# A change to a kernel

A Trainium2 kernel in Tile for eight cores. Each change is traced through the code before it is run; then its result is given, and at the end why.

## The inputs

From the reference program:

~~~python
kernel_name = 'mk_sandwich_d1_jaxref_r8_326368'
~~~

The reference program's inputs, by name, type and shape, before any split over the cores:

~~~text
L0_attn_x: bfloat16 [2, 512, 256]
L0_attn_Wqkv: bfloat16 [768, 256]
L0_attn_bqkv: bfloat16 [768]
L0_attn_Wout: bfloat16 [256, 256]
L0_attn_bout: bfloat16 [256]
L0_ffn_router_w: bfloat16 [8, 256]
L0_ffn_w_gate_up: bfloat16 [8, 256, 1024]
L0_ffn_w_down: bfloat16 [8, 512, 256]
L0_ffn_shared_gate_up: bfloat16 [256, 1024]
L0_ffn_shared_down: bfloat16 [512, 256]
~~~

## The kernel

This version passes the check below.

~~~python
import numpy as np
import ml_dtypes
import concourse.bass as bass
import concourse.tile as tile
from concourse import mybir
from concourse.libnrt import (
    PhysicalAddress,
    get_dma_mask_from_physical,
    logical_to_physical_core_id,
)
F32 = mybir.dt.float32
F16 = mybir.dt.float16
BF16 = mybir.dt.bfloat16
ALU = mybir.AluOpType
ACT = mybir.ActivationFunctionType
AX = mybir.AxisListType
EPS = 1e-5
CAP = 64
NEG = -1.0e30
def input_shard_spec():
    return {"L0_attn_x": ("core_a", None, None)}
def _consts():
    i = np.arange(32)[:, None]
    p = np.arange(128)[None, :]
    m = np.stack([np.where(p > 4 * i + j, NEG, 0.0) for j in range(4)])
    mask = np.tile(m, (1, 4, 1)).astype(ml_dtypes.bfloat16)
    i32 = np.tile(np.eye(32), (4, 1)).astype(ml_dtypes.bfloat16)
    par = np.zeros((128, 2), np.float32)
    par[(np.arange(128) // 16) % 2 == 0, 0] = 0.25
    par[(np.arange(128) // 16) % 2 == 1, 1] = 0.25
    return mask, i32, par
def kernel(tc: tile.TileContext, ins: dict, outs: list) -> None:
    nc = tc.nc
    V, S, G, T = nc.vector, nc.scalar, nc.gpsimd, nc.tensor
    x = ins["L0_attn_x"]
    wqkv, bqkv = ins["L0_attn_Wqkv"], ins["L0_attn_bqkv"]
    wout, bout = ins["L0_attn_Wout"], ins["L0_attn_bout"]
    rw = ins["L0_ffn_router_w"]
    wgu, wdn = ins["L0_ffn_w_gate_up"], ins["L0_ffn_w_down"]
    sgu, sdn = ins["L0_ffn_shared_gate_up"], ins["L0_ffn_shared_down"]
    out = outs[0]
    mask_np, i32_np, par_np = _consts()
    mask_d = nc.inline_tensor(mask_np, name="cmask")
    i32_d = nc.inline_tensor(i32_np, name="ci32")
    par_d = nc.inline_tensor(par_np, name="cpar")
    pid = nc.partition_id()
    j = pid % 4
    with (
        tc.sbuf_pool(name="sb", bufs=1) as sb,
        tc.psum_pool(name="ps", bufs=8) as pp,
    ):
        def sbt(shape, dt, name):
            return sb.tile(shape, dt, name=name)
        def pst(shape, dt, name):
            return pp.tile(shape, dt, name=name, tag="ps")
        recv = sbt([128, 8, 256], BF16, "recv")
        G.memset(recv[:].rearrange("p a b -> p (a b)").bitcast(F32), 0.0)
        with tc.collective(
            replica_groups=[list(range(8))], shared_outs=[recv[:]], sems=1
        ) as cc:
            (rsem,) = cc.sems
            xa = sbt([128, 4, 256], BF16, "xa")
            nc.sync.dma_start(out=xa[:], in_=x[0].rearrange("(m p) d -> p m d", p=128))
            wq = sbt([128, 6, 256], BF16, "wq")
            nc.scalar.dma_start(out=wq[:], in_=wqkv[:, :].rearrange("(b p) h -> p b h", p=128))
            mask = sbt([128, 128], BF16, "mask")
            nc.sync.dma_start(out=mask[:], in_=mask_d[bass.ds(j, 1), :, :].rearrange("a p f -> (a p) f"))
            i32 = sbt([128, 32], BF16, "i32")
            nc.scalar.dma_start(out=i32[:], in_=i32_d[:, :])
            par = sbt([128, 2], F32, "par")
            nc.scalar.dma_start(out=par[:], in_=par_d[:, :])
            bq = sbt([128, 6], BF16, "bq")
            nc.scalar.dma_start(out=bq[:], in_=bqkv[:].rearrange("(b p) -> p b", p=128))
            wo = sbt([128, 2, 256], BF16, "wo")
            nc.sync.dma_start(out=wo[:], in_=wout[:, :].rearrange("(b p) h -> p b h", p=128))
            xq = sbt([128, 1, 256], BF16, "xq")
            nc.sync.dma_start(
                out=xq[:],
                in_=x[0].rearrange("(i q) d -> i q d", q=4)[:, bass.ds(j, 1), :],
            )
            bo = sbt([128, 256], BF16, "bo")
            V.memset(bo[:], 0.0)
            nc.sync.dma_start(out=bo[0:1, :], in_=bout[:].rearrange("(a d) -> a d", a=1))
            rwt = sbt([8, 256], BF16, "rwt")
            nc.sync.dma_start(out=rwt[:], in_=rw[:, :])
            sg_w = sbt([128, 2, 1024], BF16, "sg_w")
            nc.sync.dma_start(out=sg_w[:], in_=sgu[:, :].rearrange("(k p) f -> p k f", p=128))
            sd_w = sbt([128, 4, 256], BF16, "sd_w")
            nc.sync.dma_start(out=sd_w[:], in_=sdn[:, :].rearrange("(k p) f -> p k f", p=128))
            eg_w, ed_w = [], []
            for e in range(8):
                g_ = sbt([128, 2, 1024], BF16, f"eg{e}")
                nc.sync.dma_start(out=g_[:], in_=wgu[e].rearrange("(k p) f -> p k f", p=128))
                d_ = sbt([128, 4, 256], BF16, f"ed{e}")
                nc.sync.dma_start(out=d_[:], in_=wdn[e].rearrange("(k p) f -> p k f", p=128))
                eg_w.append(g_)
                ed_w.append(d_)
            epsc = sbt([128, 1], F32, "epsc")
            V.memset(epsc[:], EPS)
            idb = sbt([128, 128], BF16, "idb")
            G.memset(idb[:], 1.0)
            G.affine_select(out=idb[:], in_=idb[:], pattern=[[1, 128]], compare_op=ALU.is_equal,
                            fill=0.0, base=0, channel_multiplier=-1)
            idh = sbt([128, 128], F16, "idh")
            V.tensor_copy(out=idh[:], in_=idb[:])
            ones0 = sbt([128, 128], BF16, "ones0")
            V.memset(ones0[:], 0.0)
            V.memset(ones0[0:1, :], 1.0)
            tri = sbt([128, 128], BF16, "tri")
            G.memset(tri[:], 1.0)
            G.affine_select(out=tri[:], in_=tri[:], pattern=[[1, 128]], compare_op=ALU.is_ge,
                            fill=0.0, base=0, channel_multiplier=-1)
            iot = sbt([128, 8 * CAP], F16, "iot")
            G.iota(iot[:], pattern=[[1, 8 * CAP]], base=0, channel_multiplier=0,
                   allow_small_or_imprecise_dtypes=True)
            ebase = sbt([128, 8], F32, "ebase")
            G.iota(ebase[:], pattern=[[CAP, 8]], base=-1, channel_multiplier=0,
                   allow_small_or_imprecise_dtypes=True)
            pT = [sbt([128, 16, 128], BF16, f"pT{m}") for m in range(4)]
            for m in range(1, 4):
                G.memset(pT[m][:, :, 0:32 * m], 0.0)
            vt = sbt([128, 4, 16, 17], F16, "vt")
            V.memset(vt[:, :, :, 16:17], 1.0)
            st = sbt([128, 4, 6], F32, "st")
            mv = sbt([128, 4, 2], F32, "mv")
            for m in range(4):
                V.bn_stats(out=st[:, m, :], in_=xa[:, m, :])
                V.bn_aggr(out=mv[:, m, :], in_=st[:, m, :])
            rs = sbt([128, 4], F32, "rs")
            def rstd(dst, var, name):
                lnv = sbt(list(dst.shape), F32, name)
                S.activation(out=lnv[:], in_=var, func=ACT.Ln, bias=epsc[:], scale=1.0)
                S.activation(out=dst, in_=lnv[:], func=ACT.Exp, scale=-0.5)
            rstd(rs[:], mv[:, :, 1], "lnv1")
            xn = sbt([128, 4, 256], F16, "xn")
            for m in range(4):
                V.tensor_scalar(out=xn[:, m, :], in0=xa[:, m, :], scalar1=mv[:, m, 0:1],
                                scalar2=rs[:, m:m + 1], op0=ALU.subtract, op1=ALU.mult)
            wT = sbt([128, 2, 768], BF16, "wT")
            for k in range(2):
                p = pst([128, 768], BF16, "pw")
                for b in range(6):
                    T.transpose(out=p[:, b * 128:(b + 1) * 128], in_=wq[:, b, k * 128:(k + 1) * 128],
                                identity=idb[:])
                (V.tensor_copy if k == 0 else S.copy)(out=wT[:, k, :], in_=p[:])
            xT = sbt([128, 2, 512], F16, "xT")
            for k in range(2):
                p = pst([128, 512], F16, "px")
                for m in range(4):
                    T.transpose(out=p[:, m * 128:(m + 1) * 128], in_=xn[:, m, k * 128:(k + 1) * 128],
                                identity=idh[:])
                (V.tensor_copy if k == 0 else S.copy)(out=xT[:, k, :], in_=p[:])
            jp = j
            qp = pst([128, 2, 128], F32, "qp")
            for hb in range(2):
                for k in range(2):
                    T.matmul(out=qp[:, hb, :], lhsT=wT[:, k, hb * 128:(hb + 1) * 128],
                             rhs=xT[:, k, bass.DynSlice(jp, 128, 4)], start=(k == 0), stop=(k == 1))
            q2 = sbt([128, 2, 2, 128], F16, "q2")
            bqs = sbt([128, 2, 2], F32, "bqs")
            for hb in range(2):
                V.tensor_scalar(out=bqs[:, hb, :], in0=par[:], scalar1=bq[:, hb:hb + 1], scalar2=None, op0=ALU.mult)
            for hb in range(2):
                for c in range(2):
                    if c == 0:
                        V.tensor_scalar(out=q2[:, hb, c, :], in0=qp[:, hb, :], scalar1=par[:, c:c + 1],
                                        scalar2=bqs[:, hb, c:c + 1], op0=ALU.mult, op1=ALU.add)
                    else:
                        S.activation(out=q2[:, hb, c, :], in_=qp[:, hb, :], func=ACT.Identity,
                                     bias=bqs[:, hb, c:c + 1], scale=par[:, c:c + 1])
            kT = sbt([128, 2, 512], F16, "kT")
            for hb in range(2):
                p = pst([128, 512], F32, "pk")
                for k in range(2):
                    T.matmul(out=p[:], lhsT=wT[:, k, 256 + hb * 128:256 + (hb + 1) * 128],
                             rhs=xT[:, k, :], start=(k == 0), stop=(k == 1))
                if hb == 0:
                    V.tensor_scalar(out=kT[:, hb, :], in0=p[:], scalar1=bq[:, 2 + hb:3 + hb], scalar2=None, op0=ALU.add)
                else:
                    S.activation(out=kT[:, hb, :], in_=p[:], func=ACT.Identity, bias=bq[:, 2 + hb:3 + hb])
            for mm in range(2):
                p = pst([128, 2, 256], F32, "pv")
                for m2 in range(2):
                    m = mm * 2 + m2
                    for k in range(2):
                        T.matmul(out=p[:, m2, :], lhsT=xT[:, k, m * 128:(m + 1) * 128],
                                 rhs=wT[:, k, 512:768], start=(k == 0), stop=(k == 1))
                for m2 in range(2):
                    V.tensor_copy(
                        out=vt[:, mm * 2 + m2, :, 0:16],
                        in_=p[:, m2, :].rearrange("p (h d) -> p h d", h=16))
            op = pst([128, 16, 17], F32, "op")
            for m in range(4):
                nq = 128 - 32 * m
                for g in range(4):
                    r = slice(32 * g, 32 * g + 32)
                    sp = pst([128, 2, 2, nq], F32, "sp")
                    for hb in range(2):
                        T.matmul(out=sp[:, hb, :, :], lhsT=kT[r, hb, m * 128:(m + 1) * 128],
                                 rhs=q2[r, hb, :, 32 * m:128], start=(hb == 0), stop=False,
                                 skip_group_check=True)
                    T.matmul(out=sp[:, :, :, 0:32].rearrange("p a b c -> p (a b) c"), lhsT=mask[r, :],
                             rhs=i32[r, :].unsqueeze(1).broadcast_to([32, 4, 32]), start=False, stop=True,
                             skip_group_check=True)
                    dst = pT[m][:].rearrange("p (a g c) q -> p a g c q", a=2, g=4)[:, :, g, :, 32 * m:128]
                    S.activation(out=dst, in_=sp[:], func=ACT.Exp)
                for h in range(16):
                    T.matmul(out=op[:, h, :], lhsT=pT[m][:, h, :], rhs=vt[:, m, h, :],
                             start=(m == 0 and h == 0), stop=(m == 3), skip_group_check=True)
            rc = sbt([128, 16], F32, "rc")
            V.reciprocal(out=rc[:], in_=op[:, :, 16])
            on = sbt([128, 16, 16], F16, "on")
            V.tensor_tensor(out=on[:], in0=op[:, :, 0:16], in1=rc[:].unsqueeze(2).broadcast_to([128, 16, 16]), op=ALU.mult)
            oT = sbt([128, 2, 128], F16, "oT")
            p = pst([128, 2, 128], F16, "po")
            for k in range(2):
                T.transpose(out=p[:, k, :], in_=on[:].rearrange("p h d -> p (h d)")[:, k * 128:(k + 1) * 128], identity=idh[:])
            V.tensor_scalar(out=oT[:, 0, :], in0=p[:, 0, :], scalar1=bq[:, 4:5], scalar2=None, op0=ALU.add)
            S.activation(out=oT[:, 1, :], in_=p[:, 1, :], func=ACT.Identity, bias=bq[:, 5:6])
            woT = sbt([128, 2, 256], BF16, "woT")
            p = pst([128, 2, 256], BF16, "pwo")
            for k in range(2):
                for b in range(2):
                    T.transpose(out=p[:, k, b * 128:(b + 1) * 128], in_=wo[:, b, k * 128:(k + 1) * 128], identity=idb[:])
            V.tensor_copy(out=woT[:], in_=p[:])
            rT = sbt([128, 2, 8], BF16, "rT")
            p = pst([128, 2, 8], BF16, "prw")
            for k in range(2):
                T.transpose(out=p[:, k, :], in_=rwt[:, k * 128:(k + 1) * 128], identity=idb[0:8, 0:8])
            V.tensor_copy(out=rT[:], in_=p[:])
            ap = pst([128, 256], F32, "ap")
            T.matmul(out=ap[:], lhsT=ones0[:], rhs=bo[:], start=True, stop=False)
            for k in range(2):
                T.matmul(out=ap[:], lhsT=oT[:, k, :], rhs=woT[:, k, :], start=False, stop=(k == 1))
            def stats(src, name):
                s_ = sbt([128, 6], F32, name + "s")
                V.bn_stats(out=s_[:], in_=src)
                m_ = sbt([128, 2], F32, name + "m")
                V.bn_aggr(out=m_[:], in_=s_[:])
                r_ = sbt([128, 1], F32, name + "r")
                rstd(r_[:], m_[:, 1:2], name + "l")
                return m_, r_
            m2, r2 = stats(ap[:], "ln2")
            y1 = sbt([128, 256], F32, "y1")
            V.scalar_tensor_tensor(out=y1[:], in0=ap[:], scalar=r2[:], in1=xq[:, 0, :], op0=ALU.mult, op1=ALU.add)
            m3, r3 = stats(y1[:], "ln3")
            hn = sbt([128, 256], F16, "hn")
            V.tensor_scalar(out=hn[:], in0=y1[:], scalar1=m3[:, 0:1], scalar2=r3[:], op0=ALU.subtract, op1=ALU.mult)
            c1 = sbt([128, 1], F32, "c1")
            V.tensor_tensor(out=c1[:], in0=m2[:, 0:1], in1=r2[:], op=ALU.mult)
            y = sbt([128, 256], F32, "y")
            V.tensor_scalar(out=y[:], in0=y1[:], scalar1=c1[:], scalar2=None, op0=ALU.subtract)
            hT = sbt([128, 2, 128], F16, "hT")
            p = pst([128, 2, 128], F16, "ph")
            for k in range(2):
                T.transpose(out=p[:, k, :], in_=hn[:, k * 128:(k + 1) * 128], identity=idh[:])
            V.tensor_copy(out=hT[:], in_=p[:])
            lp = pst([128, 8], F32, "lp")
            for k in range(2):
                T.matmul(out=lp[:], lhsT=hT[:, k, :], rhs=rT[:, k, :], start=(k == 0), stop=(k == 1))
            mx = sbt([128, 1], F32, "mx")
            V.reduce_max(out=mx[:], in_=lp[:], axis=AX.X)
            oh = sbt([128, 8], BF16, "oh")
            V.tensor_scalar(out=oh[:], in0=lp[:], scalar1=mx[:], scalar2=None, op0=ALU.is_equal)
            ge = sbt([128, 1], F32, "ge")
            S.activation(out=ge[:], in_=mx[:], func=ACT.Exp, scale=-1.0)
            ga = sbt([128, 1], F32, "ga")
            V.tensor_scalar(out=ga[:], in0=ge[:], scalar1=1.0, scalar2=None, op0=ALU.add)
            V.reciprocal(out=ga[:], in_=ga[:])
            cp = pst([128, 8], F32, "cp")
            T.matmul(out=cp[:], lhsT=tri[:], rhs=oh[:], start=True, stop=True)
            ps1 = sbt([128, 8], F32, "ps1")
            V.tensor_tensor(out=ps1[:], in0=cp[:], in1=ebase[:], op=ALU.add)
            ps2 = sbt([128, 8], F32, "ps2")
            pos = sbt([128, 1], F32, "pos")
            V.scalar_tensor_tensor(out=ps2[:], in0=ps1[:], scalar=1.0, in1=oh[:], op0=ALU.mult, op1=ALU.mult, accum_out=pos[:])
            P0 = sbt([128, 8 * CAP], F16, "P0")
            V.tensor_scalar(out=P0[:], in0=iot[:], scalar1=pos[:], scalar2=None, op0=ALU.is_equal)
            xs = sbt([128, 256], F16, "xs")
            V.tensor_scalar(out=xs[:], in0=hn[:], scalar1=ga[:], scalar2=None, op0=ALU.mult)
            xsT = sbt([128, 2, 8 * CAP], F16, "xsT")
            for k in range(2):
                p = pst([128, 512], F32, "pxs")
                T.matmul(out=p[:], lhsT=xs[:, k * 128:(k + 1) * 128], rhs=P0[:], start=True, stop=True)
                (V.tensor_copy if k == 0 else S.copy)(out=xsT[:, k, :], in_=p[:])
            PT = sbt([128, 4, 128], F16, "PT")
            p = pst([128, 4, 128], F16, "ppt")
            for b in range(4):
                T.transpose(out=p[:, b, :], in_=P0[:, b * 128:(b + 1) * 128], identity=idh[:])
            V.tensor_copy(out=PT[:], in_=p[:])
            fp = pst([128, 256], F32, "fp")
            gp = pst([128, 4, 128], F32, "gp")
            up = pst([128, 4, 128], F32, "up")
            for fb in range(8):
                for k in range(2):
                    T.matmul(out=(gp if fb < 4 else up)[:, fb % 4, :], lhsT=sg_w[:, k, fb * 128:(fb + 1) * 128],
                             rhs=hT[:, k, :], start=(k == 0), stop=(k == 1))
            sgs = sbt([128, 4, 128], BF16, "sgs")
            S.activation(out=sgs[:], in_=gp[:], func=ACT.Silu)
            hs = sbt([128, 4, 128], BF16, "hs")
            V.tensor_tensor(out=hs[:], in0=sgs[:], in1=up[:], op=ALU.mult)
            for k in range(4):
                T.matmul(out=fp[:], lhsT=hs[:, k, :], rhs=sd_w[:, k, :], start=(k == 0), stop=False)
            for pr in range(4):
                dp = pst([128, 256], F32, "dp")
                for ee in range(2):
                    e = pr * 2 + ee
                    gu = pst([128, 8, CAP], F32, "gu")
                    for fb in range(8):
                        for k in range(2):
                            T.matmul(out=gu[:, fb, :], lhsT=eg_w[e][:, k, fb * 128:(fb + 1) * 128],
                                     rhs=xsT[:, k, e * CAP:(e + 1) * CAP], start=(k == 0), stop=(k == 1))
                    sg = sbt([128, 4, CAP], BF16, f"sg{e}")
                    S.activation(out=sg[:], in_=gu[:, 0:4, :], func=ACT.Silu)
                    hh = sbt([128, 4, CAP], BF16, f"hh{e}")
                    V.tensor_tensor(out=hh[:], in0=sg[:], in1=gu[:, 4:8, :], op=ALU.mult)
                    for k in range(4):
                        T.matmul(out=dp[64 * ee:64 * ee + 64, :], lhsT=hh[:, k, :], rhs=ed_w[e][:, k, :],
                                 start=(k == 0), stop=(k == 3))
                ob = sbt([128, 256], BF16, f"ob{pr}")
                V.tensor_copy(out=ob[:], in_=dp[:])
                T.matmul(out=fp[:], lhsT=PT[:, pr, :], rhs=ob[:], start=False, stop=(pr == 3))
            m4, r4 = stats(fp[:], "ln4")
            fn = sbt([128, 256], F32, "fn")
            V.tensor_scalar(out=fn[:], in0=fp[:], scalar1=m4[:, 0:1], scalar2=r4[:], op0=ALU.subtract, op1=ALU.mult)
            mine = sbt([128, 256], BF16, "mine")
            V.tensor_tensor(out=mine[:], in0=fn[:], in1=y[:], op=ALU.add)
            for arm in tc.SwitchCoreId([mybir.EngineType.Pool], n=128):
                me = arm.logical % 8
                l0 = arm.logical - me
                phys0 = logical_to_physical_core_id(l0, arm.node_id_4)
                if me == 0:
                    tot = 0
                    for r in range(1, 8):
                        ph = logical_to_physical_core_id(l0 + r, arm.node_id_4)
                        tot += bin(get_dma_mask_from_physical(ph, phys0)).count("1")
                    cc.wait_entry_barrier(synchronizes=[recv[:]])
                    cc.wait_inc(rsem, tot, acquire=[recv[:]])
                else:
                    pa = PhysicalAddress.from_phys(phys0)
                    cc.remote_dma(
                        recv[:, me, :], mine[:], remote_sem=rsem, pid=pa.pnc, routing_id=pa.rid,
                        dma_engine_mask=get_dma_mask_from_physical(arm.pa.phys, phys0),
                    )
            ov = out.rearrange("b (i q) d -> i b q d", q=4)
            nc.scalar.dma_start(out=ov[:, 0, 0, :], in_=mine[:])
            nc.sync.dma_start(out=ov[:, 0, 1:4, :], in_=recv[:, 1:4, :])
            nc.scalar.dma_start(out=ov[:, 1, :, :], in_=recv[:, 4:8, :])
~~~

## The check

Each version is built for the chip and then run in the instruction-level simulator with its race detector on. The run must end, and the outputs must be finite and agree with the reference within bounds. A version can fail by a data race, a semaphore race, a deadlock, NaN or inf, wrong values, a read of memory that it has not written, or a refusal by the build. The simulator fills memory that was never written with NaN and refuses most reads of bytes that still belong to an earlier tile. Tile gives a tile its slot at its first write; tiles of one tag take their slots in the order in which the code first writes them, while other ready work may be reordered; a deadlock over slots is found when the kernel is built.

## Change 1, to the kernel above

~~~diff
--- before.py
+++ after.py
@@ -24,11 +24,12 @@
     p = np.arange(128)[None, :]
     m = np.stack([np.where(p > 4 * i + j, NEG, 0.0) for j in range(4)])
     mask = np.tile(m, (1, 4, 1)).astype(ml_dtypes.bfloat16)
-    i32 = np.tile(np.eye(32), (4, 1)).astype(ml_dtypes.bfloat16)
-    par = np.zeros((128, 2), np.float32)
-    par[(np.arange(128) // 16) % 2 == 0, 0] = 0.25
-    par[(np.arange(128) // 16) % 2 == 1, 1] = 0.25
-    return mask, i32, par
+    cst = np.zeros((128, 162), np.float32)
+    cst[:, 0:128] = np.triu(np.ones((128, 128)))
+    cst[:, 128:160] = np.tile(np.eye(32), (4, 1))
+    cst[:, 160] = 0.25 * ((np.arange(128) // 16) % 2 == 0)
+    cst[:, 161] = 0.25 * ((np.arange(128) // 16) % 2 == 1)
+    return mask, cst.astype(ml_dtypes.bfloat16)
 def kernel(tc: tile.TileContext, ins: dict, outs: list) -> None:
     nc = tc.nc
     V, S, G, T = nc.vector, nc.scalar, nc.gpsimd, nc.tensor
@@ -39,50 +40,54 @@
     wgu, wdn = ins["L0_ffn_w_gate_up"], ins["L0_ffn_w_down"]
     sgu, sdn = ins["L0_ffn_shared_gate_up"], ins["L0_ffn_shared_down"]
     out = outs[0]
-    mask_np, i32_np, par_np = _consts()
+    mask_np, cst_np = _consts()
     mask_d = nc.inline_tensor(mask_np, name="cmask")
-    i32_d = nc.inline_tensor(i32_np, name="ci32")
-    par_d = nc.inline_tensor(par_np, name="cpar")
+    cst_d = nc.inline_tensor(cst_np, name="ccst")
     pid = nc.partition_id()
     j = pid % 4
     with (
         tc.sbuf_pool(name="sb", bufs=1) as sb,
-        tc.psum_pool(name="ps", bufs=8) as pp,
+        tc.psum_pool(name="ps", bufs=7) as pp,
+        tc.psum_pool(name="pacc", bufs=1) as pacc,
     ):
         def sbt(shape, dt, name):
             return sb.tile(shape, dt, name=name)
         def pst(shape, dt, name):
             return pp.tile(shape, dt, name=name, tag="ps")
         recv = sbt([128, 8, 256], BF16, "recv")
-        G.memset(recv[:].rearrange("p a b -> p (a b)").bitcast(F32), 0.0)
-        with tc.collective(
-            replica_groups=[list(range(8))], shared_outs=[recv[:]], sems=1
-        ) as cc:
+        V.memset(recv[:].rearrange("p a b -> p (a b)").bitcast(F32), 0.0)
+        idb = sbt([128, 128], BF16, "idb")
+        V.memset(idb[:], 1.0)
+        G.affine_select(out=idb[:], in_=idb[:], pattern=[[1, 128]], compare_op=ALU.is_equal,
+                        fill=0.0, base=0, channel_multiplier=-1)
+        with (
+            tc.collective(replica_groups=[list(range(8))], shared_outs=[recv[:]], sems=1) as cc,
+            tc.manual_schedule(engines={mybir.EngineType.PE, mybir.EngineType.SP, mybir.EngineType.Activation}),
+        ):
             (rsem,) = cc.sems
             xa = sbt([128, 4, 256], BF16, "xa")
-            nc.sync.dma_start(out=xa[:], in_=x[0].rearrange("(m p) d -> p m d", p=128))
+            S.dma_start(out=xa[:], in_=x[0].rearrange("(m p) d -> p m d", p=128))
             wq = sbt([128, 6, 256], BF16, "wq")
-            nc.scalar.dma_start(out=wq[:], in_=wqkv[:, :].rearrange("(b p) h -> p b h", p=128))
-            mask = sbt([128, 128], BF16, "mask")
-            nc.sync.dma_start(out=mask[:], in_=mask_d[bass.ds(j, 1), :, :].rearrange("a p f -> (a p) f"))
-            i32 = sbt([128, 32], BF16, "i32")
-            nc.scalar.dma_start(out=i32[:], in_=i32_d[:, :])
-            par = sbt([128, 2], F32, "par")
-            nc.scalar.dma_start(out=par[:], in_=par_d[:, :])
-            bq = sbt([128, 6], BF16, "bq")
-            nc.scalar.dma_start(out=bq[:], in_=bqkv[:].rearrange("(b p) -> p b", p=128))
-            wo = sbt([128, 2, 256], BF16, "wo")
-            nc.sync.dma_start(out=wo[:], in_=wout[:, :].rearrange("(b p) h -> p b h", p=128))
+            S.dma_start(out=wq[:], in_=wqkv[:, :].rearrange("(b p) h -> p b h", p=128))
             xq = sbt([128, 1, 256], BF16, "xq")
             nc.sync.dma_start(
                 out=xq[:],
                 in_=x[0].rearrange("(i q) d -> i q d", q=4)[:, bass.ds(j, 1), :],
             )
+            mask = sbt([128, 128], BF16, "mask")
+            nc.sync.dma_start(out=mask[:], in_=mask_d[bass.ds(j, 1), :, :].rearrange("a p f -> (a p) f"))
+            cst = sbt([128, 162], BF16, "cst")
+            S.dma_start(out=cst[:], in_=cst_d[:, :])
+            tri, i32 = cst[:, 0:128], cst[:, 128:160]
+            brow = sbt([8, 256], BF16, "brow")
+            S.dma_start(out=brow[0:6, 0:128], in_=bqkv[:].rearrange("(b p) -> b p", p=128))
+            wo = sbt([128, 2, 256], BF16, "wo")
+            S.dma_start(out=wo[:], in_=wout[:, :].rearrange("(b p) h -> p b h", p=128))
+            rwt = sbt([8, 256], BF16, "rwt")
+            S.dma_start(out=rwt[:], in_=rw[:, :])
             bo = sbt([128, 256], BF16, "bo")
             V.memset(bo[:], 0.0)
-            nc.sync.dma_start(out=bo[0:1, :], in_=bout[:].rearrange("(a d) -> a d", a=1))
-            rwt = sbt([8, 256], BF16, "rwt")
-            nc.sync.dma_start(out=rwt[:], in_=rw[:, :])
+            S.dma_start(out=bo[0:1, :], in_=bout[:].rearrange("(a d) -> a d", a=1))
             sg_w = sbt([128, 2, 1024], BF16, "sg_w")
             nc.sync.dma_start(out=sg_w[:], in_=sgu[:, :].rearrange("(k p) f -> p k f", p=128))
             sd_w = sbt([128, 4, 256], BF16, "sd_w")
@@ -95,108 +100,105 @@
                 nc.sync.dma_start(out=d_[:], in_=wdn[e].rearrange("(k p) f -> p k f", p=128))
                 eg_w.append(g_)
                 ed_w.append(d_)
-            epsc = sbt([128, 1], F32, "epsc")
-            V.memset(epsc[:], EPS)
-            idb = sbt([128, 128], BF16, "idb")
-            G.memset(idb[:], 1.0)
-            G.affine_select(out=idb[:], in_=idb[:], pattern=[[1, 128]], compare_op=ALU.is_equal,
-                            fill=0.0, base=0, channel_multiplier=-1)
+            pT = [sbt([128, 16, 128], BF16, f"pT{m}") for m in range(4)]
+            V.memset(pT[3][:, :, 0:96], 0.0)
+            G.memset(pT[1][:, :, 0:32], 0.0)
+            G.memset(pT[2][:, :, 0:64], 0.0)
             idh = sbt([128, 128], F16, "idh")
             V.tensor_copy(out=idh[:], in_=idb[:])
-            ones0 = sbt([128, 128], BF16, "ones0")
-            V.memset(ones0[:], 0.0)
-            V.memset(ones0[0:1, :], 1.0)
-            tri = sbt([128, 128], BF16, "tri")
-            G.memset(tri[:], 1.0)
-            G.affine_select(out=tri[:], in_=tri[:], pattern=[[1, 128]], compare_op=ALU.is_ge,
-                            fill=0.0, base=0, channel_multiplier=-1)
+            vt = sbt([128, 4, 16, 17], F16, "vt")
+            V.memset(vt[:, :, :, 16:17], 1.0)
+            onesb = sbt([128, 128], BF16, "onesb")
+            V.memset(onesb[:], 0.0)
+            V.memset(onesb[0:1, :], 1.0)
+            onesh = sbt([128, 128], F16, "onesh")
+            V.tensor_copy(out=onesh[:], in_=onesb[:])
+            erow = sbt([128, 8], F16, "erow")
+            G.iota(erow[:], pattern=[[CAP, 8]], base=-1, channel_multiplier=0,
+                   allow_small_or_imprecise_dtypes=True)
             iot = sbt([128, 8 * CAP], F16, "iot")
             G.iota(iot[:], pattern=[[1, 8 * CAP]], base=0, channel_multiplier=0,
                    allow_small_or_imprecise_dtypes=True)
-            ebase = sbt([128, 8], F32, "ebase")
-            G.iota(ebase[:], pattern=[[CAP, 8]], base=-1, channel_multiplier=0,
-                   allow_small_or_imprecise_dtypes=True)
-            pT = [sbt([128, 16, 128], BF16, f"pT{m}") for m in range(4)]
-            for m in range(1, 4):
-                G.memset(pT[m][:, :, 0:32 * m], 0.0)
-            vt = sbt([128, 4, 16, 17], F16, "vt")
-            V.memset(vt[:, :, :, 16:17], 1.0)
-            st = sbt([128, 4, 6], F32, "st")
-            mv = sbt([128, 4, 2], F32, "mv")
-            for m in range(4):
-                V.bn_stats(out=st[:, m, :], in_=xa[:, m, :])
-                V.bn_aggr(out=mv[:, m, :], in_=st[:, m, :])
-            rs = sbt([128, 4], F32, "rs")
-            def rstd(dst, var, name):
-                lnv = sbt(list(dst.shape), F32, name)
-                S.activation(out=lnv[:], in_=var, func=ACT.Ln, bias=epsc[:], scale=1.0)
-                S.activation(out=dst, in_=lnv[:], func=ACT.Exp, scale=-0.5)
-            rstd(rs[:], mv[:, :, 1], "lnv1")
-            xn = sbt([128, 4, 256], F16, "xn")
-            for m in range(4):
-                V.tensor_scalar(out=xn[:, m, :], in0=xa[:, m, :], scalar1=mv[:, m, 0:1],
-                                scalar2=rs[:, m:m + 1], op0=ALU.subtract, op1=ALU.mult)
+            def stats(src, name):
+                s_ = sbt([128, 6], F32, name + "s")
+                V.bn_stats(out=s_[:], in_=src)
+                m_ = sbt([128, 2], F32, name + "m")
+                V.bn_aggr(out=m_[:], in_=s_[:])
+                r_ = sbt([128, 1], F32, name + "r")
+                G.tensor_scalar(out=r_[:], in0=m_[:, 1:2], scalar1=EPS, scalar2=-0.5, op0=ALU.add, op1=ALU.pow)
+                return m_, r_
+            S.activation(out=onesh[0:1, 0:1], in_=onesb[0:1, 0:1], func=ACT.Exp, scale=0.0)
+            par = sbt([128, 2], F32, "par")
+            V.tensor_copy(out=par[:], in_=cst[:, 160:162])
             wT = sbt([128, 2, 768], BF16, "wT")
-            for k in range(2):
-                p = pst([128, 768], BF16, "pw")
-                for b in range(6):
-                    T.transpose(out=p[:, b * 128:(b + 1) * 128], in_=wq[:, b, k * 128:(k + 1) * 128],
-                                identity=idb[:])
-                (V.tensor_copy if k == 0 else S.copy)(out=wT[:, k, :], in_=p[:])
-            xT = sbt([128, 2, 512], F16, "xT")
-            for k in range(2):
-                p = pst([128, 512], F16, "px")
-                for m in range(4):
-                    T.transpose(out=p[:, m * 128:(m + 1) * 128], in_=xn[:, m, k * 128:(k + 1) * 128],
-                                identity=idh[:])
-                (V.tensor_copy if k == 0 else S.copy)(out=xT[:, k, :], in_=p[:])
-            jp = j
+            def w_part(lo, hi):
+                for k in range(2):
+                    p = pst([128, (hi - lo) * 128], BF16, f"pw{lo}")
+                    for b in range(lo, hi):
+                        T.transpose(out=p[:, (b - lo) * 128:(b - lo + 1) * 128],
+                                    in_=wq[:, b, k * 128:(k + 1) * 128], identity=idb[:])
+                    S.copy(out=wT[:, k, lo * 128:hi * 128], in_=p[:])
+            xnb, mvb = [], []
+            xsrc = [xa[:, 0, :], xq[:, 0, :], xa[:, 1, :], xa[:, 2, :], xa[:, 3, :]]
+            for t in range(5):
+                mvb.append(stats(xsrc[t], f"l1{t}"))
+            for t in range(5):
+                xn_ = sbt([128, 256], F16, f"xn{t}")
+                V.tensor_scalar(out=xn_[:], in0=xsrc[t], scalar1=mvb[t][0][:, 0:1], scalar2=mvb[t][1][:],
+                                op0=ALU.subtract, op1=ALU.mult)
+                xnb.append(xn_)
+            def x_T(t, eng):
+                o = sbt([128, 2, 128], F16, f"xT{t}")
+                p = pst([128, 2, 128], F16, "px")
+                for k in range(2):
+                    T.transpose(out=p[:, k, :], in_=xnb[t][:, k * 128:(k + 1) * 128], identity=idh[:])
+                eng(out=o[:], in_=p[:])
+                return o
+            kT = [sbt([128, 2, 128], F16, f"kT{m}") for m in range(4)]
+            def k_proj(m, xt, eng):
+                p = pst([128, 2, 128], F32, "pk")
+                for hb in range(2):
+                    for k in range(2):
+                        T.matmul(out=p[:, hb, :], lhsT=wT[:, k, 256 + hb * 128:256 + (hb + 1) * 128],
+                                 rhs=xt[:, k, :], start=(k == 0), stop=(k == 1))
+                eng(out=kT[m][:], in_=p[:])
+            def v_proj(m, xt, eng):
+                p = pst([128, 256], F32, "pv")
+                for k in range(2):
+                    T.matmul(out=p[:], lhsT=xt[:, k, :], rhs=wT[:, k, 512:768], start=(k == 0), stop=(k == 1))
+                eng(out=vt[:, m, :, 0:16], in_=p[:].rearrange("p (h d) -> p h d", h=16))
+            bT = sbt([128, 8], F32, "bT")
+            p = pst([128, 8], BF16, "pb")
+            T.transpose(out=p[:, 0:6], in_=brow[0:6, 0:128], identity=idb[0:6, 0:6])
+            V.tensor_copy(out=bT[:, 0:6], in_=p[:, 0:6])
+            bvb = sbt([128, 2], BF16, "bvb")
+            V.tensor_copy(out=bvb[:], in_=bT[:, 4:6])
+            bqs = sbt([128, 2, 2], F32, "bqs")
+            for hb in range(2):
+                V.tensor_scalar(out=bqs[:, hb, :], in0=par[:], scalar1=bT[:, hb:hb + 1], scalar2=None, op0=ALU.mult)
+            w_part(0, 4)
+            xT0 = x_T(0, V.tensor_copy)
+            k_proj(0, xT0, V.tensor_copy)
+            xTq = x_T(1, S.copy)
             qp = pst([128, 2, 128], F32, "qp")
             for hb in range(2):
                 for k in range(2):
                     T.matmul(out=qp[:, hb, :], lhsT=wT[:, k, hb * 128:(hb + 1) * 128],
-                             rhs=xT[:, k, bass.DynSlice(jp, 128, 4)], start=(k == 0), stop=(k == 1))
+                             rhs=xTq[:, k, :], start=(k == 0), stop=(k == 1))
             q2 = sbt([128, 2, 2, 128], F16, "q2")
-            bqs = sbt([128, 2, 2], F32, "bqs")
             for hb in range(2):
-                V.tensor_scalar(out=bqs[:, hb, :], in0=par[:], scalar1=bq[:, hb:hb + 1], scalar2=None, op0=ALU.mult)
-            for hb in range(2):
-                for c in range(2):
-                    if c == 0:
-                        V.tensor_scalar(out=q2[:, hb, c, :], in0=qp[:, hb, :], scalar1=par[:, c:c + 1],
-                                        scalar2=bqs[:, hb, c:c + 1], op0=ALU.mult, op1=ALU.add)
-                    else:
-                        S.activation(out=q2[:, hb, c, :], in_=qp[:, hb, :], func=ACT.Identity,
-                                     bias=bqs[:, hb, c:c + 1], scale=par[:, c:c + 1])
-            kT = sbt([128, 2, 512], F16, "kT")
-            for hb in range(2):
-                p = pst([128, 512], F32, "pk")
-                for k in range(2):
-                    T.matmul(out=p[:], lhsT=wT[:, k, 256 + hb * 128:256 + (hb + 1) * 128],
-                             rhs=xT[:, k, :], start=(k == 0), stop=(k == 1))
-                if hb == 0:
-                    V.tensor_scalar(out=kT[:, hb, :], in0=p[:], scalar1=bq[:, 2 + hb:3 + hb], scalar2=None, op0=ALU.add)
-                else:
-                    S.activation(out=kT[:, hb, :], in_=p[:], func=ACT.Identity, bias=bq[:, 2 + hb:3 + hb])
-            for mm in range(2):
-                p = pst([128, 2, 256], F32, "pv")
-                for m2 in range(2):
-                    m = mm * 2 + m2
-                    for k in range(2):
-                        T.matmul(out=p[:, m2, :], lhsT=xT[:, k, m * 128:(m + 1) * 128],
-                                 rhs=wT[:, k, 512:768], start=(k == 0), stop=(k == 1))
-                for m2 in range(2):
-                    V.tensor_copy(
-                        out=vt[:, mm * 2 + m2, :, 0:16],
-                        in_=p[:, m2, :].rearrange("p (h d) -> p h d", h=16))
-            op = pst([128, 16, 17], F32, "op")
-            for m in range(4):
+                V.tensor_scalar(out=q2[:, hb, 0, :], in0=qp[:, hb, :], scalar1=par[:, 0:1],
+                                scalar2=bqs[:, hb, 0:1], op0=ALU.mult, op1=ALU.add)
+                S.activation(out=q2[:, hb, 1, :], in_=qp[:, hb, :], func=ACT.Identity,
+                             bias=bqs[:, hb, 1:2], scale=par[:, 1:2])
+            op = pacc.tile([128, 16, 17], F32, name="op", tag="acc")
+            def scores(m):
                 nq = 128 - 32 * m
                 for g in range(4):
                     r = slice(32 * g, 32 * g + 32)
                     sp = pst([128, 2, 2, nq], F32, "sp")
                     for hb in range(2):
-                        T.matmul(out=sp[:, hb, :, :], lhsT=kT[r, hb, m * 128:(m + 1) * 128],
+                        T.matmul(out=sp[:, hb, :, :], lhsT=kT[m][r, hb, :],
                                  rhs=q2[r, hb, :, 32 * m:128], start=(hb == 0), stop=False,
                                  skip_group_check=True)
                     T.matmul(out=sp[:, :, :, 0:32].rearrange("p a b c -> p (a b) c"), lhsT=mask[r, :],
@@ -204,19 +206,30 @@
                              skip_group_check=True)
                     dst = pT[m][:].rearrange("p (a g c) q -> p a g c q", a=2, g=4)[:, :, g, :, 32 * m:128]
                     S.activation(out=dst, in_=sp[:], func=ACT.Exp)
-                for h in range(16):
-                    T.matmul(out=op[:, h, :], lhsT=pT[m][:, h, :], rhs=vt[:, m, h, :],
-                             start=(m == 0 and h == 0), stop=(m == 3), skip_group_check=True)
-            rc = sbt([128, 16], F32, "rc")
-            V.reciprocal(out=rc[:], in_=op[:, :, 16])
-            on = sbt([128, 16, 16], F16, "on")
-            V.tensor_tensor(out=on[:], in0=op[:, :, 0:16], in1=rc[:].unsqueeze(2).broadcast_to([128, 16, 16]), op=ALU.mult)
-            oT = sbt([128, 2, 128], F16, "oT")
-            p = pst([128, 2, 128], F16, "po")
-            for k in range(2):
-                T.transpose(out=p[:, k, :], in_=on[:].rearrange("p h d -> p (h d)")[:, k * 128:(k + 1) * 128], identity=idh[:])
-            V.tensor_scalar(out=oT[:, 0, :], in0=p[:, 0, :], scalar1=bq[:, 4:5], scalar2=None, op0=ALU.add)
-            S.activation(out=oT[:, 1, :], in_=p[:, 1, :], func=ACT.Identity, bias=bq[:, 5:6])
+            def pv(m):
+                for g in range(4):
+                    for hb in range(2):
+                        for c in range(2):
+                            h = hb * 8 + 2 * g + c
+                            T.matmul(out=op[:, h, :], lhsT=pT[m][:, h, :], rhs=vt[:, m, h, :],
+                                     start=(m == 0 and g + hb + c == 0), stop=(m == 3), skip_group_check=True)
+            scores(0)
+            w_part(4, 6)
+            xT1 = x_T(2, V.tensor_copy)
+            k_proj(1, xT1, V.tensor_copy)
+            scores(1)
+            v_proj(0, xT0, V.tensor_copy)
+            xT2 = x_T(3, V.tensor_copy)
+            k_proj(2, xT2, V.tensor_copy)
+            pv(0)
+            scores(2)
+            xT3 = x_T(4, V.tensor_copy)
+            k_proj(3, xT3, V.tensor_copy)
+            v_proj(1, xT1, V.tensor_copy)
+            pv(1)
+            scores(3)
+            v_proj(2, xT2, V.tensor_copy)
+            v_proj(3, xT3, V.tensor_copy)
             woT = sbt([128, 2, 256], BF16, "woT")
             p = pst([128, 2, 256], BF16, "pwo")
             for k in range(2):
@@ -228,33 +241,37 @@
             for k in range(2):
                 T.transpose(out=p[:, k, :], in_=rwt[:, k * 128:(k + 1) * 128], identity=idb[0:8, 0:8])
             V.tensor_copy(out=rT[:], in_=p[:])
+            pv(2)
+            pv(3)
             ap = pst([128, 256], F32, "ap")
-            T.matmul(out=ap[:], lhsT=ones0[:], rhs=bo[:], start=True, stop=False)
+            T.matmul(out=ap[:], lhsT=onesb[:], rhs=bo[:], start=True, stop=False)
+            for k in range(2):
+                T.matmul(out=ap[:], lhsT=bvb[:, k:k + 1].broadcast_to([128, 128]), rhs=woT[:, k, :], start=False, stop=False)
+            rc = sbt([128, 16], F32, "rc")
+            V.reciprocal(out=rc[:], in_=op[:, :, 16])
+            on = sbt([128, 16, 16], F16, "on")
+            oT = sbt([128, 2, 128], F16, "oT")
+            for k in range(2):
+                h8 = slice(8 * k, 8 * k + 8)
+                V.tensor_tensor(out=on[:, h8, :], in0=op[:, h8, 0:16],
+                                in1=rc[:, h8].unsqueeze(2).broadcast_to([128, 8, 16]), op=ALU.mult)
+                p = pst([128, 128], F16, "po")
+                T.transpose(out=p[:], in_=on[:, h8, :].rearrange("p h d -> p (h d)"), identity=idh[:])
+                (S.copy if k == 0 else V.tensor_copy)(out=oT[:, k, :], in_=p[:])
             for k in range(2):
                 T.matmul(out=ap[:], lhsT=oT[:, k, :], rhs=woT[:, k, :], start=False, stop=(k == 1))
-            def stats(src, name):
-                s_ = sbt([128, 6], F32, name + "s")
-                V.bn_stats(out=s_[:], in_=src)
-                m_ = sbt([128, 2], F32, name + "m")
-                V.bn_aggr(out=m_[:], in_=s_[:])
-                r_ = sbt([128, 1], F32, name + "r")
-                rstd(r_[:], m_[:, 1:2], name + "l")
-                return m_, r_
             m2, r2 = stats(ap[:], "ln2")
             y1 = sbt([128, 256], F32, "y1")
             V.scalar_tensor_tensor(out=y1[:], in0=ap[:], scalar=r2[:], in1=xq[:, 0, :], op0=ALU.mult, op1=ALU.add)
             m3, r3 = stats(y1[:], "ln3")
             hn = sbt([128, 256], F16, "hn")
             V.tensor_scalar(out=hn[:], in0=y1[:], scalar1=m3[:, 0:1], scalar2=r3[:], op0=ALU.subtract, op1=ALU.mult)
-            c1 = sbt([128, 1], F32, "c1")
-            V.tensor_tensor(out=c1[:], in0=m2[:, 0:1], in1=r2[:], op=ALU.mult)
-            y = sbt([128, 256], F32, "y")
-            V.tensor_scalar(out=y[:], in0=y1[:], scalar1=c1[:], scalar2=None, op0=ALU.subtract)
             hT = sbt([128, 2, 128], F16, "hT")
             p = pst([128, 2, 128], F16, "ph")
             for k in range(2):
                 T.transpose(out=p[:, k, :], in_=hn[:, k * 128:(k + 1) * 128], identity=idh[:])
-            V.tensor_copy(out=hT[:], in_=p[:])
+            V.tensor_copy(out=hT[:, 0, :], in_=p[:, 0, :])
+            S.copy(out=hT[:, 1, :], in_=p[:, 1, :])
             lp = pst([128, 8], F32, "lp")
             for k in range(2):
                 T.matmul(out=lp[:], lhsT=hT[:, k, :], rhs=rT[:, k, :], start=(k == 0), stop=(k == 1))
@@ -263,68 +280,97 @@
             oh = sbt([128, 8], BF16, "oh")
             V.tensor_scalar(out=oh[:], in0=lp[:], scalar1=mx[:], scalar2=None, op0=ALU.is_equal)
             ge = sbt([128, 1], F32, "ge")
-            S.activation(out=ge[:], in_=mx[:], func=ACT.Exp, scale=-1.0)
+            S.activation(out=ge[:], in_=mx[:], func=ACT.Tanh, scale=0.5)
             ga = sbt([128, 1], F32, "ga")
-            V.tensor_scalar(out=ga[:], in0=ge[:], scalar1=1.0, scalar2=None, op0=ALU.add)
-            V.reciprocal(out=ga[:], in_=ga[:])
+            G.tensor_scalar(out=ga[:], in0=ge[:], scalar1=1.0, scalar2=0.5, op0=ALU.add, op1=ALU.mult)
+            fp = pacc.tile([128, 256], F32, name="fp", tag="acc")
+            gp = pst([128, 4, 128], F32, "gp")
+            up = pst([128, 4, 128], F32, "up")
+            def sh_gu(dst, fo):
+                for fb in range(4):
+                    for k in range(2):
+                        T.matmul(out=dst[:, fb, :], lhsT=sg_w[:, k, (fo + fb) * 128:(fo + fb + 1) * 128],
+                                 rhs=hT[:, k, :], start=(k == 0), stop=(k == 1))
             cp = pst([128, 8], F32, "cp")
-            T.matmul(out=cp[:], lhsT=tri[:], rhs=oh[:], start=True, stop=True)
-            ps1 = sbt([128, 8], F32, "ps1")
-            V.tensor_tensor(out=ps1[:], in0=cp[:], in1=ebase[:], op=ALU.add)
+            T.matmul(out=cp[:], lhsT=onesh[:], rhs=erow[:], start=True, stop=False)
+            T.matmul(out=cp[:], lhsT=tri, rhs=oh[:], start=False, stop=True)
+            sh_gu(gp, 0)
             ps2 = sbt([128, 8], F32, "ps2")
             pos = sbt([128, 1], F32, "pos")
-            V.scalar_tensor_tensor(out=ps2[:], in0=ps1[:], scalar=1.0, in1=oh[:], op0=ALU.mult, op1=ALU.mult, accum_out=pos[:])
+            V.scalar_tensor_tensor(out=ps2[:], in0=cp[:], scalar=1.0, in1=oh[:], op0=ALU.mult, op1=ALU.mult, accum_out=pos[:])
+            Pg = sbt([128, 8 * CAP], F16, "Pg")
+            for hf in range(2):
+                cs = slice(hf * 4 * CAP, (hf + 1) * 4 * CAP)
+                V.tensor_scalar(out=Pg[:, cs], in0=iot[:, cs], scalar1=pos[:], scalar2=ga[:], op0=ALU.is_equal, op1=ALU.mult)
+            xsT = sbt([128, 2, 8 * CAP], F16, "xsT")
+            for hf in range(2):
+                cs = slice(hf * 4 * CAP, (hf + 1) * 4 * CAP)
+                for k in range(2):
+                    p = pst([128, 4 * CAP], F32, "pxs")
+                    T.matmul(out=p[:], lhsT=hn[:, k * 128:(k + 1) * 128], rhs=Pg[:, cs], start=True, stop=True)
+                    (V.tensor_copy if k == 0 else S.copy)(out=xsT[:, k, cs], in_=p[:])
             P0 = sbt([128, 8 * CAP], F16, "P0")
             V.tensor_scalar(out=P0[:], in0=iot[:], scalar1=pos[:], scalar2=None, op0=ALU.is_equal)
-            xs = sbt([128, 256], F16, "xs")
-            V.tensor_scalar(out=xs[:], in0=hn[:], scalar1=ga[:], scalar2=None, op0=ALU.mult)
-            xsT = sbt([128, 2, 8 * CAP], F16, "xsT")
-            for k in range(2):
-                p = pst([128, 512], F32, "pxs")
-                T.matmul(out=p[:], lhsT=xs[:, k * 128:(k + 1) * 128], rhs=P0[:], start=True, stop=True)
-                (V.tensor_copy if k == 0 else S.copy)(out=xsT[:, k, :], in_=p[:])
+            c1 = sbt([128, 1], F32, "c1")
+            G.tensor_tensor(out=c1[:], in0=m2[:, 0:1], in1=r2[:], op=ALU.mult)
+            y = sbt([128, 256], F32, "y")
+            G.tensor_scalar(out=y[:], in0=y1[:], scalar1=c1[:], scalar2=None, op0=ALU.subtract)
             PT = sbt([128, 4, 128], F16, "PT")
+            ob = [sbt([128, 256], BF16, f"ob{pr}") for pr in range(4)]
+            hhs = {}
+            def gate_up(e):
+                gu = pst([128, 8, CAP], F32, "gu")
+                for fb in range(8):
+                    for k in range(2):
+                        T.matmul(out=gu[:, fb, :], lhsT=eg_w[e][:, k, fb * 128:(fb + 1) * 128],
+                                 rhs=xsT[:, k, e * CAP:(e + 1) * CAP], start=(k == 0), stop=(k == 1))
+                sg = sbt([128, 4, CAP], BF16, f"sg{e}")
+                S.activation(out=sg[:], in_=gu[:, 0:4, :], func=ACT.Silu)
+                hh = sbt([128, 4, CAP], BF16, f"hh{e}")
+                V.tensor_tensor(out=hh[:], in0=sg[:], in1=gu[:, 4:8, :], op=ALU.mult)
+                hhs[e] = hh
+            def down(pr):
+                dp = pst([128, 256], F32, "dp")
+                for k in range(4):
+                    for ee in range(2):
+                        e = pr * 2 + ee
+                        T.matmul(out=dp[64 * ee:64 * ee + 64, :], lhsT=hhs[e][:, k, :], rhs=ed_w[e][:, k, :],
+                                 start=(k == 0), stop=(k == 3), skip_group_check=True)
+                V.tensor_copy(out=ob[pr][:], in_=dp[:])
+            def unperm(pr):
+                T.matmul(out=fp[:], lhsT=PT[:, pr, :], rhs=ob[pr][:], start=False, stop=(pr == 3))
+            gate_up(0)
+            gate_up(1)
+            sh_gu(up, 4)
+            sgs = sbt([128, 4, 128], BF16, "sgs")
+            S.activation(out=sgs[:], in_=gp[:], func=ACT.Silu)
+            hs = sbt([128, 4, 128], BF16, "hs")
+            V.tensor_tensor(out=hs[:], in0=sgs[:], in1=up[:], op=ALU.mult)
             p = pst([128, 4, 128], F16, "ppt")
             for b in range(4):
                 T.transpose(out=p[:, b, :], in_=P0[:, b * 128:(b + 1) * 128], identity=idh[:])
             V.tensor_copy(out=PT[:], in_=p[:])
-            fp = pst([128, 256], F32, "fp")
-            gp = pst([128, 4, 128], F32, "gp")
-            up = pst([128, 4, 128], F32, "up")
-            for fb in range(8):
-                for k in range(2):
-                    T.matmul(out=(gp if fb < 4 else up)[:, fb % 4, :], lhsT=sg_w[:, k, fb * 128:(fb + 1) * 128],
-                             rhs=hT[:, k, :], start=(k == 0), stop=(k == 1))
-            sgs = sbt([128, 4, 128], BF16, "sgs")
-            S.activation(out=sgs[:], in_=gp[:], func=ACT.Silu)
-            hs = sbt([128, 4, 128], BF16, "hs")
-            V.tensor_tensor(out=hs[:], in0=sgs[:], in1=up[:], op=ALU.mult)
+            gate_up(2)
+            gate_up(3)
             for k in range(4):
                 T.matmul(out=fp[:], lhsT=hs[:, k, :], rhs=sd_w[:, k, :], start=(k == 0), stop=False)
-            for pr in range(4):
-                dp = pst([128, 256], F32, "dp")
-                for ee in range(2):
-                    e = pr * 2 + ee
-                    gu = pst([128, 8, CAP], F32, "gu")
-                    for fb in range(8):
-                        for k in range(2):
-                            T.matmul(out=gu[:, fb, :], lhsT=eg_w[e][:, k, fb * 128:(fb + 1) * 128],
-                                     rhs=xsT[:, k, e * CAP:(e + 1) * CAP], start=(k == 0), stop=(k == 1))
-                    sg = sbt([128, 4, CAP], BF16, f"sg{e}")
-                    S.activation(out=sg[:], in_=gu[:, 0:4, :], func=ACT.Silu)
-                    hh = sbt([128, 4, CAP], BF16, f"hh{e}")
-                    V.tensor_tensor(out=hh[:], in0=sg[:], in1=gu[:, 4:8, :], op=ALU.mult)
-                    for k in range(4):
-                        T.matmul(out=dp[64 * ee:64 * ee + 64, :], lhsT=hh[:, k, :], rhs=ed_w[e][:, k, :],
-                                 start=(k == 0), stop=(k == 3))
-                ob = sbt([128, 256], BF16, f"ob{pr}")
-                V.tensor_copy(out=ob[:], in_=dp[:])
-                T.matmul(out=fp[:], lhsT=PT[:, pr, :], rhs=ob[:], start=False, stop=(pr == 3))
+            down(0)
+            gate_up(4)
+            gate_up(5)
+            unperm(0)
+            down(1)
+            gate_up(6)
+            gate_up(7)
+            unperm(1)
+            down(2)
+            unperm(2)
+            down(3)
+            unperm(3)
             m4, r4 = stats(fp[:], "ln4")
-            fn = sbt([128, 256], F32, "fn")
-            V.tensor_scalar(out=fn[:], in0=fp[:], scalar1=m4[:, 0:1], scalar2=r4[:], op0=ALU.subtract, op1=ALU.mult)
+            fc = sbt([128, 256], F32, "fc")
+            V.tensor_scalar(out=fc[:], in0=fp[:], scalar1=m4[:, 0:1], scalar2=None, op0=ALU.subtract)
             mine = sbt([128, 256], BF16, "mine")
-            V.tensor_tensor(out=mine[:], in0=fn[:], in1=y[:], op=ALU.add)
+            V.scalar_tensor_tensor(out=mine[:], in0=fc[:], scalar=r4[:], in1=y[:], op0=ALU.mult, op1=ALU.add)
             for arm in tc.SwitchCoreId([mybir.EngineType.Pool], n=128):
                 me = arm.logical % 8
                 l0 = arm.logical - me
~~~

### Trace

1. Hunks in order.
- `_consts`: triangle, four stacked identities and 0.25 selectors are packed into `cst` [128,162] bf16.
- Pools: tag "ps" drops from 8 to 7 slots; new pool `pacc`, bufs=1, tag "acc", holds `op` and `fp`.
- `recv` memset moves to V; `idb` moves ahead of the collective; `manual_schedule` covers PE, SP and Activation.
- Loads move between queues; `brow` [8,256] replaces `bq`.
- `stats` uses G `pow`; `erow`/`onesh` replace `ebase`; `tri` comes from `cst`.
- Attention is blocked by m with `xT{t}`, `kT[m]`, `scores`, `pv`; the k bias goes away and the v bias enters `ap`.
- Router: Tanh gate, `Pg`, `cp` with two matmuls; the MoE loop is split into `gate_up`, `down`, `unperm`; the final combine changes.

2. Constants. `np.triu` gives 1 for f >= p; the old select kept f - p >= 0, the same matrix. Columns 128:160 hold the identity that `i32` reads with `i32[r, :]`. Columns 160:162 hold the 0.25 selectors, exact in bf16, copied by V into fp32 `par`. All 162 columns are filled by one DMA before any read, so nothing is unwritten.

3. Bias path. `brow[0:6, 0:128]` is written by DMA and only that block is transposed, against `idb[0:6, 0:6]`. The output is 6 bf16 columns: an even count from a tile start, so the pair rule for 2-byte transposes in the Trainium skill's PSUM page is met. `V.tensor_copy(out=bT[:, 0:6], in_=p[:, 0:6])` reads exactly those columns. `bqs` uses 0 and 1, `bvb` uses 4 and 5. Columns 6 and 7 of `bT` are never read.

4. Does dropping the k bias change values? q·(k+b) differs from q·k by q·b, constant over keys for one query and head, so it cancels between numerator and column 16 of `op`. The v bias: `lhsT=bvb[:, k:k+1].broadcast_to([128, 128])` gives every output row sum_p bv[p]·woT[p,k,n]; formerly bv was added to `oT` after normalisation. Equal. A stationary column step of 0 lies within the -1,023 to 1,024 range given on the tensor engine page for Fast Weight Load.

5. Query columns. The old code picked columns j, j+4, … of `xT`; `xq` loads rows 4i+j and is normalised as t=1 in `xsrc`. `xTq` is thus the same set in the same order. t=0,2,3,4 are xa blocks 0..3, and `x_T(0)`, `x_T(2)`, `x_T(3)`, `x_T(4)` feed k/v with m=0,1,2,3. Indices agree.

6. Weights before use. `w_part(0, 4)` writes `wT` columns 0:512, covering q (0:256) and k (256:512). `w_part(4, 6)` writes 512:768 and comes in code before the first `v_proj(0, ...)`. Closed by that order and Tile's tracking.

7. Flags in `op`. `h = hb * 8 + 2 * g + c`, the "(a g c)" head order used for `dst`. First trip m=0: g=hb=c=0 gives h=0 with start=True, clearing the bank's bits; h=1, 8, 9, 2, … find clear bits and overwrite. m=1..3 accumulate. PE is held in code order, and 16·17·4 = 1088 bytes fit one bank. All rows of `pT[m]` are written: memset 0:32m, Exp 32m:128 for all four g. `vt[:, m]` is written by `v_proj(m)` before `pv(m)` in each case: 0 before 0, 1 before 1, 2 and 3 before `pv(2)`.

8. `scores`: `sp` at nq=128 is 2·2·128·4 = 2048 bytes, one bank. The hb=0 start clears the bank, hb=1 overwrites clear columns, and the mask adds to columns whose bits are set. Each g is a different row tile, but each has its own `sp` tile, hence its own bank; reuse waits for the Exp.

9. Slots: 7 with PE and ACT in fixed order; can they wait on each other? First fills: pb(1), pw(2,3), px(4), pk(5), px(6), qp(7), then sp needs a slot that one of these has freed. The four sp are freed by Exps that need only PE work already issued. Then `w_part(4, 6)` copies follow the Exps on ACT as on PE. Middle: `ap` stays live from before `rc` through y1, with po tiles alongside; two or three live tiles. `op` lives outside the tag.

10. Last part: `lp`, `cp`, `gp`, four pxs, gu0, gu1, `up`, ppt, gu2, gu3, dp. `gp` is freed by `sgs`, which sits on ACT after Silu of gu0 and gu1 and before Silu of gu2. While `gp` is held, pxs, gu0 and gu1 need pxs copies (V, ACT) already ahead in order. `up` takes a slot freed by `cp` or a pxs. ppt is freed by V alone. No wait points backwards in PE or ACT order.

11. Tag "acc": `fp` is first written after `gate_up(3)`, once `op` was read by `rc` and both `on` halves; these lead to `ap` and all of the router, so they precede. Does a group stay open with `start=False` in between? `fp` has its bank alone, and `unperm(0)` to `unperm(3)` accumulate with the last stopping at pr=3.

12. `down`: k outer, ee inner, start at k=0 for partitions 0:64 and 64:128. The zero region is the written quadrants, so the ee=1 start leaves ee=0's bits alone. This interleaving is safe.

13. Router arithmetic. `erow` holds -1, 63, …, 447 on every row, exact in fp16; `onesh` has only row 0 set, so the first matmul adds `erow` once. The warm-up Exp writes `onesh[0:1, 0:1]` = exp(0·1) = 1, unchanged. (tanh(mx/2)+1)/2 is the sigmoid. `Pg` carries the gate, and hnᵀ·Pg equals the former (hn·ga)ᵀ·P0 up to fp16 rounding of the gate. `PT` still comes from ungated `P0`.

14. Engine legality. Every G operand is SBUF, `m_`, `ge`, `m2`, `r2` and `y1` among them. V instructions with two tensors read at most one from PSUM: `cp` with `oh`, `op` with `rc`, `gu` with `sg`, `ap` with `xq`, `up` with `sgs`. `fc` then `mine` is (fp-m4)·r4 + y; legal and equal. Whether G's `pow` is accepted the Trainium skill does not say; (var+EPS)^-0.5 is the right value if it is. Shared-bank reads of `hT` by V and ACT belong to one tile, which Tile orders.

15. `recv` zeroing now on V: could a peer's write land before it? The memset is ahead of `tc.collective(... shared_outs=[recv[:]])`, which names the buffer, and `cc.wait_entry_barrier` remains. The collective's internals are not printed. ACT's DMA queue has one early data wait, `bo` on a V memset that needs nothing from ACT.

16. Weighing: no certain fault was found. Residual risks are the G `pow`, a slot cycle under manual order, and the collective entry after a V memset. The riskiest new access is `fp` taking `op`'s only slot; it is closed by the `on` reads standing upstream of `hT`, hence of every matmul into `fp`. The forecast is a pass.

Verdict before the run: it passes the check (chance of passing: 82 in 100).

### Result

The version was refused by the build.

~~~text
AssertionError: tensor_scalar on nc.gpsimd: op0=add and op1=pow must each be one of bypass, add, subtract, mult, max, min, is_equal, is_gt, is_ge, is_le, is_lt, the Pool engine's TENSOR_SCALAR op set (neuron-cc: NCC_IXCG966 "Instruction engine check failed (Pool)"; a bit-vector op pair is a Vector-engine-only form there, NCC_IBIR766). not_equal and the bit-vector ops run on nc.vector.tensor_scalar; divide, pow, mod and abs_max on neither engine's tensor_scalar
~~~

## Trying a fix

The message refuses `tensor_scalar` on `nc.gpsimd` because `op1=pow` is outside the Pool set it lists; `op0=add` is inside it. Change 1 brought this in with the last instruction of `stats`, `G.tensor_scalar(... op0=ALU.add, op1=ALU.pow)`, replacing `rstd`. Step 14 left its legality open. The message also rules out `pow` on the Vector engine's `tensor_scalar`, so moving the line to V would not help. All eight calls of `stats` pass through this one line: five for `l1{t}`, then `ln2`, `ln3`, `ln4`. The other G `tensor_scalar` calls use add with mult, or subtract, all listed. A repair must supply (var+EPS)^-0.5 another way. The earlier version's Ln with bias EPS followed by Exp with scale -0.5 does so; it also needs `epsc`, which the change deleted.

~~~diff
--- before.py
+++ after.py
@@ -120,4 +120,6 @@
             G.iota(iot[:], pattern=[[1, 8 * CAP]], base=0, channel_multiplier=0,
                    allow_small_or_imprecise_dtypes=True)
+            epsc = sbt([128, 1], F32, "epsc")
+            V.memset(epsc[:], EPS)
             def stats(src, name):
                 s_ = sbt([128, 6], F32, name + "s")
@@ -126,5 +128,7 @@
                 V.bn_aggr(out=m_[:], in_=s_[:])
                 r_ = sbt([128, 1], F32, name + "r")
-                G.tensor_scalar(out=r_[:], in0=m_[:, 1:2], scalar1=EPS, scalar2=-0.5, op0=ALU.add, op1=ALU.pow)
+                l_ = sbt([128, 1], F32, name + "l")
+                S.activation(out=l_[:], in_=m_[:, 1:2], func=ACT.Ln, bias=epsc[:], scale=1.0)
+                S.activation(out=r_[:], in_=l_[:], func=ACT.Exp, scale=-0.5)
                 return m_, r_
             S.activation(out=onesh[0:1, 0:1], in_=onesb[0:1, 0:1], func=ACT.Exp, scale=0.0)
~~~

No `pow` remains, and the value matches the earlier `rstd`. The new risk is the fixed ACT order: sixteen activations join it. The ten early ones need only loads and V results and precede the `w_part` copies; those of `ln2`, `ln3` and `ln4` need PE work already ahead of them, so no cycle over the 7 slots forms. The nine new [128,1] tiles are small. What the refusal may have hidden, chiefly manual slot order and the collective, remains the main doubt. Chance of passing: 80 in 100.

The patched version passed the check.

The pass bears out the cause: with `pow` gone from `stats`, the version builds and passes, so the check finds no second fault in the code that the patch leaves as it was. The patch cures the fault for the check; it was not run on a chip. It gives up the move of this step to Pool and the removal of Ln. ACT, held in code order, now runs ten statistics activations before the `w_part(0, 4)` copies, an order the change did not have.

## Why change 1 failed

The rule comes from the builder's message: each op of a `tensor_scalar` has to be in the op set of the engine that runs it, so one unlisted op refuses the whole instruction, whatever its value or operands. The passing kernel met no such limit here because its `rstd` took the power as two activations on `S`, with no `ALU.pow` anywhere.

On a chip. The build refuses this version, so no program exists and nothing reaches a chip.

The trace in hindsight. Step 14 came closest and stopped short. It reached the G `pow`, left its acceptance open, noted that "(var+EPS)^-0.5 is the right value if it is", and moved on. It tested where the operands lie, but a right value and SBUF operands do not settle whether an engine takes the pair of ops. Step 16 then listed "the G `pow`" as a residual risk, wrongly ranked `fp` taking `op`'s slot as the riskiest new access, and forecast a pass. The patched version kept that slot sharing and passed.

The printed code gave a warning: the old `rstd` computed the same power through `ACT.Ln` and `ACT.Exp`, and no `ALU.pow` stood anywhere in the passing version, so the op was new on every engine. The exact op set reached the reader in the message. An engineer who knows the builder's op sets would have stopped at this line.

Step 9's "first Exp in code" is true only of the Exps in `scores`: the warm-up Exp that writes `onesh[0:1, 0:1]` stands before the Identity calls, and it reads no PSUM, so the slot argument is unchanged. In step 14 the PSUM tile that V and ACT both read is `p`, named "ph"; `hT` is their SBUF destination. The trace named no second fault, and the patched version showed none.

To carry over. When a change moves arithmetic to another engine or fuses it into one `tensor_scalar`, check `op0` and `op1` each against that engine's op set for that instruction; an op absent from the passing kernel is an open question, not a small residual risk.
